# A change to a kernel

A Trainium2 kernel in raw Bass. Each change is traced through the code before it is run; then its result is given, and at the end why.

## The inputs

From the reference program:

~~~python
kernel_name = 'mk_conv_preact_d4_conv_nhwc256_r4_08f536'
~~~

The reference program's inputs, by name, type and shape:

~~~text
x: float32 [8, 16, 16, 64]
L0_conv_weight: float32 [144, 16, 16]
L0_conv_bias: float32 [16, 16]
L0_conv_gamma: float32 [16]
L0_conv_beta: float32 [16]
L0_conv_alpha: float32 [1]
L1_conv_Wq: float32 [64, 64]
L1_conv_Wk: float32 [64, 64]
L1_conv_Wv: float32 [64, 64]
L1_conv_w_lr: float32 [64]
L1_conv_w_forget: float32 [64]
L1_conv_w_eta: float32 [64]
L1_conv_w1_0: float32 [64, 128]
L1_conv_w2_0: float32 [128, 64]
L1_conv_w1_1: float32 [64, 128]
L1_conv_w2_1: float32 [128, 64]
L2_conv_W_qkv: float32 [192, 64]
L3_conv_in_w: float32 [64, 192]
L3_conv_in_b: float32 [192]
L3_conv_out_w: float32 [64, 64]
L3_conv_out_b: float32 [64]
L3_conv_gamma: float32 [64]
L3_conv_beta: float32 [64]
~~~

## The kernel

This version passes the check below. Parts that the changes do not touch are left out, as marked.

~~~python
from contextlib import ExitStack
import numpy as np
import concourse.bass as bass
from concourse import mybir
F32 = mybir.dt.float32
BF16 = mybir.dt.bfloat16
ALU = mybir.AluOpType
ACT = mybir.ActivationFunctionType
AX_X = mybir.AxisListType.X
B, H, W, C = 8, 16, 16, 64
BH, J = 2, 4
HW = H * W
POS = J * HW
NT = 2 * POS
P = 128
E1 = 128
NS = H
TOK = B * W
NK = 9
PADW = H + 6
NHD = 8
BANK = 512
GEPS = 1e-5
GC = 0.044715
GS = float(np.sqrt(2.0 / np.pi))
EXP_PARTS = ((0, 4), (4, NK))
NORM_BANK = (7, 7, 5)
UP_BANKS = ((0, 1, 3, 7), (0, 1, 2, 3))
POOL_SET = {"zero": 1, "inv512": 2, "xpad": 3, "bd": 5, "kv": 7, "scan": 11}
ROWS_HIDDEN = (0, 2)
GRAD_SCALE = 2.0 / (W * C)
MAX_LR = 0.1
CONST_COLS = {}
def _const_layout():
    at = 0
    for name, width in (("ident", P), ("pair_half", P), ("sum16", P), ("ones64", P), ("dup64", P),
                        ("center", C), ("center_t", P), ("half_sel", 2 * P), ("tok_sel", J * P), ("gate_scale", 2),
                        ("eps", 1), ("head_sum", 2 * 32)):
        CONST_COLS[name] = (at, at + width)
        at += width
    return at
NCONST = _const_layout()
PARAM_COLS = {}
def _param_layout():
    at = 0
    for name, width in (("conv_bias", 2), ("conv_gamma", 2), ("conv_beta", 2), ("conv_alpha", 1), ("wk", P), ("wv", P),
                        ("wq", P), ("gates", 6), ("mats_e", 2 * C), ("w1_0", E1), ("w1_1", E1), ("attn_q", P),
                        ("attn_k", P), ("attn_v", P), ("scan_w", 3 * P), ("scan_b", 3), ("out_w", P), ("out_b", 1),
                        ("ln_gamma", 1), ("ln_beta", 1)):
        PARAM_COLS[name] = (at, at + width)
        at += width
    return at
NPARAM = _param_layout()
def conv_attn_scan_kernel(nc, xs_d, band_d, const_d, param_d, out_d):
    ctx = ExitStack()
    with ctx:
        def sb(name, shape):
            return ctx.enter_context(nc.sbuf_tensor(name, shape, F32))
        sems = {}
        def sem(name):
            if name not in sems:
                sems[name] = ctx.enter_context(nc.semaphore(name))
            return sems[name]
        ps = ctx.enter_context(nc.psum_tensor("ps", [P, 8, BANK], F32))
        psf = ps[:, :, :].rearrange("p b n -> p (b n)")
        const = sb("const_sb", [P, NCONST])
        param = sb("param_sb", [P, NPARAM])
        def cst(name, rows=P):
            a, b = CONST_COLS[name]
            return const[0:rows, a:b]
        def par(name):
            a, b = PARAM_COLS[name]
            return param[:, a:b]
        ident = cst("ident")
        def carve(arena):
            at = [0]
            def take(*dims):
                n = int(np.prod(dims))
                flat = arena[:, at[0]:at[0] + n]
                at[0] += n
                if len(dims) == 1:
                    return flat
                names = "abc"[:len(dims)]
                return flat.rearrange(f"p ({' '.join(names)}) -> p {' '.join(names)}", **dict(zip(names, dims)))
            return take
        arena_conv = sb("arena_conv", [P, 1536 + 1056 + 2048])
        arena_mem = sb("arena_mem", [P, 3 * 512 * 3 + 512 * 6])
        arena_att = sb("arena_att", [P, 2 * J * PADW * PADW + 2 * POS + NK * P + 2 * P])
        conv_cols, mem_cols, att_cols = carve(arena_conv), carve(arena_mem), carve(arena_att)
        xs = sb("xs_sb", [P, 2, BANK])
# ... lines 91 to 103 left out
        xc = sb("xc", [P, POS])
        xn = sb("xn", [P, POS])
        nst = sb("nst", [P, J, 6])
        nmv = sb("nmv", [P, J, 2])
# ... lines 108 to 159 left out
        aq = kraw
        kpad = att_cols(J, PADW, PADW)
        vpad = att_cols(J, PADW, PADW)
        prod2 = att_cols(2, POS)
        mx = att_cols(P)
        att = att_cols(NK, P)
        rs = att_cols(P)
        attx = (qraw, qt)
        ex = silu_ex[:, 0:NK * P]
        acc = hf
        prod = (prod2[:, 0], prod2[:, 1], uf[:, 0:POS], uf[:, POS:2 * POS])
        def momentum(m, pairs=slice(0, J)):
            return ps[:, pairs, P * m:P * m + P]
        def by_pair(buf):
            return buf.rearrange("p (j n) -> p j n", n=P)
        th1 = ps[:, 4, P:2 * P]
        def acc_half(i):
            return slice(i * POS // 2, (i + 1) * POS // 2)
        ROW = W * (H + 1)
# ... lines 179 to 200 left out
        NWC = 4
        def seq_w(buf, lo, hi):
            return buf[:, :].rearrange("p (b w s) -> p b s w", w=W, s=H + 1)[:, lo:hi, 1:H + 1, :]
        def seq_b(buf, n):
            return buf[:, :].rearrange("p (w h s) -> p s h w", w=W, h=H)[:, 1 + 2 * n:3 + 2 * n]
        def seqs_b(buf, wc):
            n = W // NWC * H * (B + 1)
            return buf[:, wc * n:(wc + 1) * n]
        def bhw(ap, n=B):
            return ap.rearrange("p (b h w) -> p b h w", b=n, h=H)
        def shifted(buf, n):
            dy, dx = 3 * (n // 3), 3 * (n % 3)
            return buf[:, :, dy:dy + H, dx:dx + W]
        block = ctx.enter_context(nc.Block())
        @block.sync
        def _(sp):
            sp.dma_start(xs[:, :, :], xs_d).then_inc(sem("x_in"), 16)
            sp.dma_start(const[:, :], const_d).then_inc(sem("const_in"), 16)
            sp.dma_start(band[:, :], band_d).then_inc(sem("band_in"), 16)
            sp.dma_start(param[:, :], param_d).then_inc(sem("param_in"), 16)
            for q, half_ready in enumerate(("xo_ready", "xo_last")):
                sp.wait_ge(sem(half_ready), 1)
                sp.dma_start(out_d[:, q, :, :], xo[:, q, :, :]).then_inc(sem("out_done"), 16)
            sp.wait_ge(sem("out_done"), 32)
        @block.gpsimd
        def _(pool):
# ... lines 227 to 230 left out
            pool.memset(v_neg[:, :], 0.0).then_inc(sem("pool_set"), 1)
            pool.memset(kpad[:, :, :, :], 0.0).then_inc(sem("pool_set"), 1)
            pool.memset(vpad[:, :, :, :], 0.0).then_inc(sem("pool_set"), 1)
            pool.wait_ge(sem("coef_ready"), 1)
            pool.sem_inc(sem("pool_past"), 1)
            with pool.Fori(0, NS) as t:
                def kept_hidden(m, new):
                    pool.wait_ge(sem(new), t + 1)
                    pool.sem_inc(sem("pool_past"), 1)
                    pool.tensor_tensor(qe[:, m, :].rearrange("p (b d) -> p b d", b=8),
                                       we[:, m, :].rearrange("p (b d) -> p b d", b=8),
                                       keep_e[:, bass.ts(t, 8)].unsqueeze(2).broadcast_to([P, 8, C]),
                                       ALU.mult).then_inc(sem("kept_" + new), 1)
                def kept_channels(kept, w, new, count):
                    pool.wait_ge(sem(new), count)
                    pool.sem_inc(sem("pool_past"), 1)
                    pool.tensor_tensor(by_pair(kept), by_pair(w), keep_d[:, bass.ts(t, J)].unsqueeze(2).broadcast_to([P, J, E1]),
                                       ALU.mult).then_inc(sem("kept_" + new), 1)
                def slope_factor(i, squared, ready, done):
                    pool.wait_ge(sem(squared), t + 1)
                    pool.sem_inc(sem("pool_past"), 1)
                    pool.tensor_scalar(z_e[:, i, :], z_sq[:, i, :], 6.0 * GC * GS, 2.0 * GS, ALU.mult, ALU.add).then_inc(sem("pool_link"), 1)
                    pool.wait_ge(sem(ready), t + 1)
                    pool.wait_ge(sem("pool_link"), 5 * t + 2 * i + 1)
                    pool.tensor_tensor(z_f[:, i, :], z_e[:, i, :], act_u[:, i, :], ALU.mult).then_inc(sem("pool_link"), 1)
                    pool.wait_ge(sem("pool_link"), 5 * t + 2 * i + 2)
                    pool.sem_inc(sem("pool_past"), 1)
                    pool.tensor_scalar(z_g[:, i, :], z_f[:, i, :], 1.0, -1.0, ALU.mult, ALU.add).then_inc(sem(done), 1)
                slope_factor(0, "z0_sq", "u0_ready", "factor0")
                slope_factor(1, "z1_sq", "u1_ready", "factor1")
                pool.wait_ge(sem("tanh0"), t + 1)
                pool.sem_inc(sem("pool_past"), 1)
                pool.tensor_scalar(z_t0[:, 1, :], z_t0[:, 0, :], 1.0, -1.0, ALU.mult, ALU.add).then_inc(sem("pool_link"), 1)
                pool.wait_ge(sem("factor0"), t + 1)
                pool.wait_ge(sem("pool_link"), 5 * t + 5)
                pool.tensor_tensor(z_p[:, 0, :], z_t0[:, 1, :], z_g[:, 0, :], ALU.mult).then_inc(sem("slope0"), 1)
                kept_channels(q10, w10, "w10_new", t + 1)
                kept_hidden(0, "w20_new")
                kept_channels(qe[:, 1, :], w11, "w11_new", t + 1)
                kept_hidden(2, "w21_new")
            def separators(buf, length):
                pool.memset(buf[:, :].rearrange("p (n s) -> p n s", s=length + 1)[:, :, 0], 0.0).then_inc(sem("pool_set"), 1)
            pool.wait_ge(sem("hf_done"), 2)
            separators(lam, H)
            separators(inp, H)
            for n in range(1, NK, 2):
                pool.wait_ge(sem("pv_ready"), n + 1)
                if n > 1:
                    pool.wait_ge(sem("odd_sum"), n // 2)
                pool.tensor_tensor(prod[0], prod[0], prod[1 + n // 2 % 2], ALU.add).then_inc(sem("odd_sum"), 1)
            pool.wait_ge(sem("pv_ready"), NK + 1)
            pool.tensor_tensor(xc[:, acc_half(0)], acc[:, acc_half(0)], xc[:, acc_half(0)], ALU.add).then_inc(sem("x3_ready"), 1)
            pool.wait_ge(sem("pv_ready"), NK + 2)
            separators(lam_b, B)
            separators(inp_b, B)
            def scan_input(n):
                pool.wait_ge(sem("silu"), n + 1)
                pool.wait_ge(sem("lam_ready"), 2 * n + 2)
                pool.tensor_tensor(seq_w(inp, 2 * n, 2 * n + 2), bhw(rest)[:, 2 * n:2 * n + 2], bhw(silu)[:, 2 * n:2 * n + 2],
                                   ALU.mult).then_inc(sem("inp_ready"), 1)
            def both_along_h(n):
                cols = slice(2 * n * ROW, 2 * (n + 1) * ROW)
                pool.wait_ge(sem("scan_w"), n + 1)
                pool.tensor_tensor(sw[:, cols], sw[:, cols], rw[:, cols], ALU.add).then_inc(sem("pool_sum"), 1)
            for n in range(3):
                scan_input(n)
            both_along_h(0)
            scan_input(3)
            for n in range(1, 4):
                both_along_h(n)
            for wc in range(NWC - 2):
                pool.wait_ge(sem("scan_b"), wc + 1)
                pool.tensor_tensor(seqs_b(fb, wc), seqs_b(fb, wc), seqs_b(rb, wc), ALU.add).then_inc(sem("pool_sum"), 1)
# ... lines 304 to 306 left out
        def _(act):
# ... lines 308 to 322 left out
            for n in (1, 0):
                if n == 0:
                    act.wait_ge(sem("bn_part"), 2)
                act.activation(xc[:, n * BANK:(n + 1) * BANK], ps[:, 2 + n, :], ACT.Copy).then_inc(sem("x1_ready"), 1)
            act.wait_ge(sem("nvar"), 1)
            act.activation(nsm[:, 2, :], nsm[:, 1, :], ACT.Sqrt, bias=cst("eps")).then_inc(sem("nstd"), 1)
            act.preload_act_table_set("gelu_apprx_tanh_and_others")
            act.wait_ge(sem("gate_done"), 1)
            act.activation(gates[:, :], psf[0:6, 0:POS], ACT.Tanh, scale=0.5).then_inc(sem("gate_sig"), 1)
            act.wait_ge(sem("kq_done"), 1)
            act.activation(sq[:, :, :], ps[:, 2:4, :], ACT.Square).then_inc(sem("kq_sq"), 1)
            act.preload_act_table_set("sqrt_and_others")
            act.activation(kraw[:, :], psf[:, 2 * BANK:4 * BANK], ACT.Copy).then_inc(sem("kraw"), 1)
            act.wait_ge(sem("kq_sum"), 1)
            act.activation(k_inv[:, :], ps[:, 0, 0:2 * J * BH], ACT.Sqrt).then_inc(sem("kq_norm"), 1)
# ... lines 338 to 341 left out
            for b2 in range(BH):
                act.activation(v_neg[:, :].rearrange("p (t j g w) -> p g t j w", t=NS, j=J, g=BH)[64 * b2:64 * b2 + 64, b2],
                               psf[64 * b2:64 * b2 + 64, 6 * BANK:8 * BANK].rearrange("p (j t w) -> p t j w", j=J, t=NS),
                               ACT.Copy, scale=-1.0).then_inc(sem("v_ready"), 1)
            act.activation(qraw[:, :], psf[:, 4 * BANK:6 * BANK], ACT.Copy).then_inc(sem("qraw"), 1)
            act.wait_ge(sem("kq_sum"), 2)
            act.activation(q_inv[:, :], ps[:, 0, 2 * J * BH:4 * J * BH], ACT.Sqrt).then_inc(sem("kq_norm"), 1)
            act.preload_act_table_set("gelu_apprx_tanh_and_others")
            act.wait_ge(sem("kbd_ready"), 1)
            act.activation(k_now[:, :], k_all[:, 0:P], ACT.Copy).then_inc(sem("k_now"), 1)
            with act.Fori(0, NS) as t:
                def hidden(i, done, ready, squared):
                    act.wait_ge(sem(done), t + 1)
                    act.activation(act_u[:, i, :], ps[:, 4, P * i:P * i + P], ACT.Gelu_apprx_tanh).then_inc(sem(ready), 1)
                    act.activation(z_sq[:, i, :], ps[:, 4, P * i:P * i + P], ACT.Square).then_inc(sem(squared), 1)
                def tanh(i, out, y, th):
                    act.wait_ge(sem(y), t + 1)
                    act.activation(out, z_y[:, i, :], ACT.Tanh, scale=GS * GC).then_inc(sem(th), 1)
                def turned(bank, m, tp, cp, scale=1.0):
                    act.wait_ge(sem(tp), t + 1)
                    act.activation(we[:, 1, :] if m == 1 else wd[:, m, :], ps[:, bank, :], ACT.Copy, scale=scale).then_inc(sem(cp), 1)
                def evicted(out, bank, col, done, ready):
                    act.wait_ge(sem(done), t + 1)
                    act.activation(out, ps[:, bank, col:col + P], ACT.Copy).then_inc(sem(ready), 1)
                hidden(0, "z0_done", "u0_ready", "z0_sq")
                evicted(h1bd[:, :], 5, 0, "h1_ps", "h1_ready")
                turned(6, 1, "w11_tp", "w11_e")
                hidden(1, "z1_done", "u1_ready", "z1_sq")
                turned(7, 2, "w21_tp", "w21_d", -0.5)
                evicted(rbd[:, :], 5, 0, "h2_ps", "r_ready")
                tanh(1, th1, "y1", "tanh1")
                tanh(0, z_t0[:, 0, :], "y0", "tanh0")
                turned(6, 0, "w20_tp", "w20_d", -0.5)
                act.wait_ge(sem("lr_tp"), t + 1)
                act.activation(tok_lr[:, :, :], ps[:, 7, :].rearrange("p (s n) -> p s n", s=4), ACT.Copy,
                               scale=lrn[:, bass.ds(t, 1)]).then_inc(sem("tok_lr"), 1)
                evicted(dhbd[:, :], 4, 3 * P, "dh1_ps", "dh1_ready")
                act.wait_ge(sem("raw_tp"), t + 1)
                act.activation(tok_raw[:, 0:3, :], ps[:, 6, 0:3 * P].rearrange("p (s n) -> p s n", s=3), ACT.Copy)\
                   .then_inc(sem("tok_raw"), 1)
                evicted(dh_tok[:, :], 7, 0, "dh1_tp", "dh_tok")
                act.activation(k_now[:, :], k_all[:, bass.ds(t * P + P, P)], ACT.Copy).then_inc(sem("k_now"), 1)
            act.wait_ge(sem("wm_tp"), 1)
            act.activation(w10m[:, :], ps[:, 6, 0:E1], ACT.Copy, scale=1.0 / B).then_inc(sem("wm_ready"), 1)
            for i in range(2):
                for n in range(4):
                    act.wait_ge(sem("zf_done"), 4 * i + n + 1)
                    act.activation(uf[:, n * BANK:(n + 1) * BANK], ps[:, UP_BANKS[i][n], :], ACT.Gelu_apprx_tanh).then_inc(sem("uf_ready"), 1)
                if i == 0:
                    act.wait_ge(sem("wm_tp"), 2)
                    act.activation(w11m[:, :], ps[:, 6, 0:E1], ACT.Copy, scale=1.0 / B).then_inc(sem("wm_ready"), 1)
            act.wait_ge(sem("nvar"), 2)
            act.activation(nsm[:, 2, :], nsm[:, 1, :], ACT.Sqrt, bias=cst("eps")).then_inc(sem("nstd"), 1)
            act.wait_ge(sem("pool_set"), POOL_SET["kv"])
            act.wait_ge(sem("aqkv_done"), 3)
            act.activation(vpad[:, :, 3:3 + H, 3:3 + W], bhw(psf[:, 4 * BANK:6 * BANK], J), ACT.Copy).then_inc(sem("av_ready"), 1)
            dph_scale = float((C // NHD) ** -0.5)
            for half, (first, end) in enumerate(EXP_PARTS):
                act.wait_ge(sem("sub_ready"), half + 1)
                act.activation(ex[:, first * P:end * P], att[:, first:end, :].rearrange("p k n -> p (k n)"), ACT.Exp,
                               scale=dph_scale).then_inc(sem("exp_done"), 1)
            def spread_heads(n, slot):
                if n >= 2:
                    act.wait_ge(sem("att_tp"), n - 1)
                act.activation(attx[n % 2][:, :].rearrange("p (h d) -> p h d", d=C // NHD),
                               psf[:, 6 * BANK + slot * P:6 * BANK + (slot + 1) * P].unsqueeze(2).broadcast_to([P, P, C // NHD]),
                               ACT.Copy).then_inc(sem("attx_ready"), 1)
            for n in range(NK + 1):
                if n in (0, 4, 8):
                    act.wait_ge(sem("p_tp"), n // 4 + 1)
                spread_heads(n, n % 8)
            act.wait_ge(sem("nvar"), 3)
            act.activation(nsm[:, 2, :], nsm[:, 1, :], ACT.Sqrt, bias=cst("eps")).then_inc(sem("nstd"), 1)
            act.preload_act_table_set("sigmoid_and_others")
            act.wait_ge(sem("pool_set"), POOL_SET["scan"])
            for n in range(4):
                act.wait_ge(sem("feat_done"), 2 * n + 1)
                act.activation(seq_w(lam, 2 * n, 2 * n + 2), bhw(ps[:, n, :], 2), ACT.Sigmoid, bias=par("scan_b")[:, 0:1])\
                   .then_inc(sem("lam_ready"), 1)
                if n == 0:
                    act.wait_ge(sem("cm_ready"), 1)
                act.wait_ge(sem("feat_done"), 2 * n + 2)
                act.activation(sig_i[:, n * BANK:(n + 1) * BANK], ps[:, 4 + n, :], ACT.Sigmoid, bias=par("scan_b")[:, 1:2])\
                   .then_inc(sem("sig_ready"), 1)
                act.activation(rest[:, n * BANK:(n + 1) * BANK], ps[:, n, :], ACT.Sigmoid, scale=-1.0, bias=forget_neg[:, :])\
                   .then_inc(sem("lam_ready"), 1)
                act.activation(seq_b(lam_b, n), bhw(ps[:, n, :], 2), ACT.Sigmoid, bias=par("scan_b")[:, 0:1])\
                   .then_inc(sem("lam_b"), 1)
            for n in range(4):
                act.wait_ge(sem("inp_ready"), n + 1)
                act.activation(seq_b(inp_b, n), seq_w(inp, 2 * n, 2 * n + 2), ACT.Copy).then_inc(sem("inp_b"), 1)
            for n in range(4):
                act.wait_ge(sem("feat_done"), 8 + n + 1)
                act.activation(og[:, n * BANK:(n + 1) * BANK], ps[:, n, :], ACT.Sigmoid, bias=par("scan_b")[:, 2:3])\
                   .then_inc(sem("og_ready"), 1)
            act.preload_act_table_set("sqrt_and_others")
            def root(q):
                act.wait_ge(sem("yvar"), 2 * q + 2)
                act.activation(yv[:, q * B:(q + 1) * B], yv[:, q * B:(q + 1) * B], ACT.Sqrt, scale=1.0 / C, bias=cst("eps"))\
                   .then_inc(sem("ystd"), 1)
# ... lines 442 to 449 left out
        def _(dve):
            linked = [0]
            def link(ins):
                linked[0] += 1
                ins.then_inc(sem("dve_link"), 1)
                dve.wait_ge(sem("dve_link"), linked[0])
            dve.wait_ge(sem("gsum0"), 1)
            dve.tensor_reduce(gst[:, 0, :], ps[:, 0, :].rearrange("p (g k) -> p g k", k=2), AX_X, ALU.add)
            link(dve.tensor_reduce(gst[:, 1, :], ps[:, 1, :].rearrange("p (g k) -> p g k", k=2), AX_X, ALU.add))
            link(dve.tensor_tensor(gst[:, 2, :], gst[:, 0, :], gst[:, 0, :], ALU.mult))
            dve.tensor_tensor(gst[:, 2, :], gst[:, 1, :], gst[:, 2, :], ALU.subtract).then_inc(sem("gvar0"), 1)
            def group_cols(row):
                return gst[:, row, :].rearrange("p (b g) -> p b g", b=B).unsqueeze(3).broadcast_to([P, B, C // 2, 2])
            def inner(q):
                return xpad[:, q, :, 1:C + 1].rearrange("p b (g k) -> p b g k", k=2)
            dve.wait_ge(sem("pool_set"), POOL_SET["xpad"])
            def less_mean(q):
                return dve.tensor_tensor(inner(q), xs[:, q, :].rearrange("p (b g k) -> p b g k", b=B, k=2), group_cols(0), ALU.subtract)
            less_mean(0)
            dve.wait_ge(sem("gstd0"), 1)
            link(dve.reciprocal(gst[:, 3, :], gst[:, 3, :]))
            for q in range(2):
                if q == 1:
# ... lines 473 to 479 left out
            mean, var = cmv[:, :, 0], cmv[:, :, 1]
            link(dve.tensor_tensor(csum[:, 0, :], mean, par("conv_bias"), ALU.add))
            link(dve.tensor_tensor(csum[:, 1, :], csum[:, 0, :], csum[:, 0, :], ALU.mult))
            dve.tensor_tensor(csum[:, 1, :], csum[:, 1, :], var, ALU.add).then_inc(sem("csum"), 1)
# ... lines 484 to 487 left out
            dve.wait_ge(sem("cstd"), 1)
            link(dve.reciprocal(csm[:, 2, :], csm[:, 2, :]))
            link(dve.tensor_tensor(csm[:, 4, :], csm[:, 2, :], par("conv_gamma"), ALU.mult))
            link(dve.tensor_tensor(csm[:, 3, :], par("conv_bias"), csm[:, 0, :], ALU.subtract))
            link(dve.tensor_tensor(csm[:, 3, :], csm[:, 3, :], csm[:, 4, :], ALU.mult))
            link(dve.tensor_tensor(csm[:, 5, :], csm[:, 3, :], par("conv_beta"), ALU.add))
            dve.tensor_scalar(alpha_n[:, :], par("conv_alpha"), -1.0, None, ALU.mult)
            dve.tensor_scalar(csm[:, 6:8, :], csm[:, 4:6, :], -1.0, None, ALU.mult).then_inc(sem("caff"), 1)
            for m in range(2):
# ... lines 497 to 501 left out
            def group_norm(n):
                for j in (2, 3, 0, 1) if n == 2 else range(J):
                    if n == 2 and j == 0:
                        dve.wait_ge(sem("x3_ready"), 1)
                    src = xc
                    if n == 0:
                        if j == 0:
                            dve.wait_ge(sem("x1_tp"), 1)
                        if j == 2:
                            dve.wait_ge(sem("x1_ready"), 1)
                        src = psf[:, 2 * BANK:4 * BANK]
                    dve.bn_stats(nst[:, j, :], src[:, j * HW:(j + 1) * HW]).then_inc(sem("bn_part"), 1)
                if n == 0:
# ... lines 515 to 526 left out
                dve.wait_ge(sem("nstd"), n + 1)
                link(dve.reciprocal(nsm[:, 5, :], nsm[:, 2, :]))
                for j in range(J):
                    dve.tensor_scalar(xn[:, j * HW:(j + 1) * HW], xc[:, j * HW:(j + 1) * HW], nsm[:, 0, j:j + 1],
                                      nsm[:, 5, j:j + 1], ALU.subtract, ALU.mult).then_inc(sem("xn_ready"), 1)
            group_norm(0)
            for n, buf, done in ((0, we[:, 0, :], "w20_new"), (1, qe[:, 2, :], "kept_w21_new")):
                dve.tensor_copy(buf.rearrange("p (b d) -> p b d", b=8),
                                par("mats_e")[:, n * C:(n + 1) * C].unsqueeze(1).broadcast_to([P, 8, C])).then_inc(sem(done), 1)
            dve.tensor_copy(by_pair(w11), par("w1_1").unsqueeze(1).broadcast_to([P, J, E1])).then_inc(sem("w11_new"), 1)
            dve.tensor_copy(by_pair(w10), par("w1_0").unsqueeze(1).broadcast_to([P, J, E1])).then_inc(sem("w10_new"), 1)
            dve.wait_ge(sem("gate_sig"), 1)
            link(dve.tensor_reduce(gsum[:, :], gates[:, :].rearrange("p (n w) -> p n w", w=W), AX_X, ALU.add))
            dve.tensor_scalar(vals[:, :], gsum[:, :], cst("gate_scale", 6)[:, 0:1], cst("gate_scale", 6)[:, 1:2], ALU.mult, ALU.add)\
               .then_inc(sem("vals"), 1)
            dve.wait_ge(sem("kq_norm"), 1)
            link(dve.tensor_scalar(k_inv[:, :], k_inv[:, :], 1e-12, None, ALU.max))
            link(dve.reciprocal(k_inv[:, :], k_inv[:, :]))
            dve.tensor_copy(nrm[:, :].rearrange("p (n c) -> p n c", c=C),
                            k_inv[:, :].unsqueeze(2).broadcast_to([P, 2 * J * BH, C])).then_inc(sem("k_spread"), 1)
# ... lines 547 to 549 left out
            for b2 in range(BH):
                s = slice(64 * b2, 64 * b2 + 64)
                last = dve.tensor_tensor(kbd[:, :].rearrange("p (t j g w) -> p g t j w", t=NS, j=J, g=BH)[s, b2],
                                         kraw[s, :].rearrange("p (j t w) -> p t j w", j=J, t=NS),
                                         psf[s, 2 * BANK:4 * BANK].rearrange("p (j t w) -> p t j w", j=J, t=NS), ALU.mult)
            last.then_inc(sem("kbd_ready"), 1)
            dve.wait_ge(sem("coef_ps"), 1)
# ... lines 557 to 564 left out
            link(dve.tensor_scalar(q_inv[:, :], q_inv[:, :], 1e-12, None, ALU.max))
            link(dve.reciprocal(q_inv[:, :], q_inv[:, :]))
            dve.tensor_copy(hf[:, :].rearrange("p (n c) -> p n c", c=C),
                            q_inv[:, :].unsqueeze(2).broadcast_to([P, 2 * J * BH, C])).then_inc(sem("q_spread"), 1)
            dve.wait_ge(sem("coef_ready"), 1)
            dve.wait_ge(sem("g21"), 1)
            def updated(m, new, grad, count):
                dve.wait_ge(sem(grad), count)
                dve.wait_ge(sem("kept_" + new), count)
                dve.tensor_tensor(by_pair(w11 if m == 1 else we[:, m, :]), momentum(m), by_pair(qe[:, m, :]), ALU.add)\
                   .then_inc(sem(new), 1)
            def updated_w10(count):
                dve.wait_ge(sem("g10"), count)
                dve.wait_ge(sem("kept_w10_new"), count)
                dve.tensor_tensor(by_pair(w10), momentum(3), by_pair(q10), ALU.add).then_inc(sem("w10_new"), 1)
            with dve.Fori(0, NS) as t:
                def mom_scale(m):
                    v = momentum(m)
                    if m in ROWS_HIDDEN:
                        v = v.rearrange("p j (g d) -> p j g d", d=C)
                        eta = eta_e[:, bass.ts(t, 8)].rearrange("p (j g) -> p j g", j=J).unsqueeze(3).broadcast_to([P, J, BH, C])
                    else:
                        eta = eta_d[:, bass.ts(t, J)].unsqueeze(2).broadcast_to([P, J, E1])
                    dve.tensor_tensor(v, v, eta, ALU.mult).then_inc(sem("scaled"), 1)
                def arg(i, squared, y):
                    dve.wait_ge(sem(squared), t + 1)
                    dve.scalar_tensor_tensor(z_y[:, i, :], z_sq[:, i, :], 1.0 / GC, ps[:, 4, P * i:P * i + P], ALU.add, ALU.mult)\
                       .then_inc(sem(y), 1)
# ... lines 593 to 614 left out
            dve.wait_ge(sem("inv_tp"), 2)
            dve.tensor_tensor(qt[:, :], qraw[:, :], psf[:, 4 * BANK:6 * BANK], ALU.mult).then_inc(sem("qt_ready"), 1)
            dve.wait_ge(sem("w20_new"), NS + 1)
            link(dve.tensor_reduce(wms[:, 0, :], we[:, 0, :].rearrange("p (b d) -> p d b", b=8), AX_X, ALU.add))
            dve.tensor_scalar(wme[:, 0, :], wms[:, 0, :], 1.0 / B, None, ALU.mult).then_inc(sem("wm_sum"), 1)
            dve.wait_ge(sem("w21_new"), NS + 1)
            link(dve.tensor_reduce(wms[:, 2, :], we[:, 2, :].rearrange("p (b d) -> p d b", b=8), AX_X, ALU.add))
            dve.tensor_scalar(wme[:, 2, :], wms[:, 2, :], 1.0 / B, None, ALU.mult).then_inc(sem("wm_sum"), 1)
            dve.wait_ge(sem("hf_done"), 1)
            dve.tensor_tensor(hf[:, :], psf[:, 4 * BANK:6 * BANK], qt[:, :], ALU.add).then_inc(sem("hf_ready"), 1)
            dve.wait_ge(sem("hf_ready"), 1)
            link(dve.tensor_tensor(xh[:, :], xc[:, :], hf[:, :], ALU.add))
            dve.wait_ge(sem("hf_done"), 2)
            link(dve.tensor_tensor(xc[:, :], psf[:, 6 * BANK:8 * BANK], xh[:, :], ALU.add))
            group_norm(1)
            dve.tensor_scalar(wout[0:C, :], par("out_w")[0:C, 0:C], par("ln_gamma")[0:C], None, ALU.mult).then_inc(sem("wout"), 1)
            dve.wait_ge(sem("pool_set"), POOL_SET["kv"] - 1)
            dve.wait_ge(sem("aqkv_done"), 1)
            dve.tensor_copy(kpad[:, :, 3:3 + H, 3:3 + W], bhw(psf[:, 2 * BANK:4 * BANK], J)).then_inc(sem("ak_ready"), 1)
            dve.wait_ge(sem("ak_ready"), 1)
            dve.wait_ge(sem("aqkv_done"), 2)
            def gate_chunk(wc):
                n = W // NWC
                dve.wait_ge(sem("og_ready"), 4)
                dve.wait_ge(sem("sum_done"), wc + 1)
                dve.tensor_tensor(bhw(tot)[:, :, :, wc * n:(wc + 1) * n],
                                  ps[:, 4 + wc, :].rearrange("p (b w h) -> p b h w", b=B, w=n),
                                  bhw(og[:, :])[:, :, :, wc * n:(wc + 1) * n], ALU.mult).then_inc(sem("tot_ready"), 1)
            for n in range(NK):
                if n >= 4:
                    dve.wait_ge(sem("qk_sum"), n - 3)
                dve.tensor_tensor(bhw(prod[n % 4], J), bhw(psf[:, 0:2 * BANK], J), shifted(kpad, n), ALU.mult).then_inc(sem("qk_dve"), 1)
            scores = psf[:, 2 * BANK:2 * BANK + NK * P].rearrange("p (k n) -> p k n", k=NK)
            dve.wait_ge(sem("qk_sum"), NK)
            link(dve.tensor_reduce(mx[:, :], scores.rearrange("p k n -> p n k"), AX_X, ALU.max))
            for first, end in EXP_PARTS:
                dve.tensor_tensor(att[:, first:end, :], scores[:, first:end, :],
                                  mx[:, :].unsqueeze(1).broadcast_to([P, end - first, P]), ALU.subtract).then_inc(sem("sub_ready"), 1)
            dve.wait_ge(sem("av_ready"), 1)
            def att_cols_of(n):
                return psf[:, n % 3 * 2 * BANK:(n % 3 + 1) * 2 * BANK]
            def times_v(n):
                dve.wait_ge(sem("att_tp"), n + 1)
                if n >= 5 and n % 2:
                    dve.wait_ge(sem("odd_sum"), n // 2 - 1)
                if n >= 6 and n % 2 == 0:
                    dve.wait_ge(sem("even_sum"), n // 2 - 2)
                out = prod[1 + n // 2 % 2] if n % 2 else acc if n == 2 else prod[3] if n else prod[0]
                dve.tensor_tensor(bhw(out, J), bhw(att_cols_of(n), J), shifted(vpad, n), ALU.mult).then_inc(sem("pv_ready"), 1)
            def add_even(n):
                dve.wait_ge(sem("pv_ready"), n + 1)
                if n > 4:
                    dve.wait_ge(sem("even_sum"), n // 2 - 2)
                dve.tensor_tensor(acc[:, :], acc[:, :], prod[3], ALU.add).then_inc(sem("even_sum"), 1)
            for n in range(NK):
                times_v(n)
                if n == 1:
                    dve.wait_ge(sem("exp_done"), 2)
                    link(dve.tensor_reduce(rs[:, :], ex.rearrange("p (k n) -> p n k", k=NK), AX_X, ALU.add))
                    dve.reciprocal(rs[:, :], rs[:, :]).then_inc(sem("att_ready"), 1)
                if n in (5, 7):
                    add_even(n - 1)
            add_even(NK - 1)
            dve.wait_ge(sem("even_sum"), 3)
            dve.wait_ge(sem("odd_sum"), NK // 2)
            link(dve.tensor_tensor(acc[:, :], acc[:, :], prod[0], ALU.add))
            dve.wait_ge(sem("att_tp"), NK + 1)
            for half in (acc_half(0), acc_half(1)):
                dve.tensor_tensor(acc[:, half], acc[:, half], att_cols_of(NK)[:, half], ALU.mult).then_inc(sem("pv_ready"), 1)
            dve.wait_ge(sem("pv_ready"), NK + 2)
            link(dve.tensor_tensor(xc[:, acc_half(1)], acc[:, acc_half(1)], xc[:, acc_half(1)], ALU.add))
            group_norm(2)
            dve.wait_ge(sem("xrow_tp"), 1)
            dve.tensor_scalar(forget_neg[:, :], par("scan_b")[:, 0:1], -1.0, None, ALU.mult)
            dve.tensor_copy(cm[:, 0:C], cst("center"))
            dve.tensor_copy(cm[:, C:2 * C], ps[:, 4, 0:C])
            dve.tensor_copy(bout[:, :], ps[:, 4, C:2 * C]).then_inc(sem("cm_ready"), 1)
            dve.wait_ge(sem("cm_ready"), 1)
            dve.tensor_tensor(xrow[:, :, :, :].rearrange("p q j (g c) -> p (q j g) c", c=C),
                              psf[:, 6 * BANK:8 * BANK].rearrange("p (n c) -> p n c", c=C),
                              bout[:, :].unsqueeze(1).broadcast_to([P, 16, C]), ALU.add).then_inc(sem("xrow_ready"), 1)
            def silu_chunk(n):
                cols = slice(n * BANK, (n + 1) * BANK)
                dve.wait_ge(sem("sig_ready"), n + 1)
                dve.scalar_tensor_tensor(silu[:, cols], ps[:, 4 + n, :], par("scan_b")[:, 1:2], sig_i[:, cols], ALU.add, ALU.mult)\
                   .then_inc(sem("silu"), 1)
            def scan_along_h(n):
                rows = slice(2 * n * ROW, 2 * (n + 1) * ROW)
                dve.wait_ge(sem("lam_ready"), 2 * n + 1)
                dve.wait_ge(sem("inp_ready"), n + 1)
                dve.tensor_tensor_scan(sw[:, rows], lam[:, rows], inp[:, rows], 0.0, ALU.mult, ALU.add)
                dve.tensor_tensor_scan(rw[:, rows][:, ::-1], lam[:, rows][:, ::-1], inp[:, rows][:, ::-1], 0.0, ALU.mult, ALU.add)\
                   .then_inc(sem("scan_w"), 1)
# ... lines 708 to 723 left out
            for q in range(2):
                for n in (2 * q, 2 * q + 1):
                    dve.wait_ge(sem("ysq"), n + 1)
                    dve.tensor_reduce(yv[:, 4 * n:4 * n + 4], ysq[:, n * 4 * C:(n + 1) * 4 * C].rearrange("p (i c) -> p i c", c=C),
                                      AX_X, ALU.add).then_inc(sem("yvar"), 1)
                dve.wait_ge(sem("ystd"), q + 1)
                link(dve.reciprocal(yv[:, q * B:(q + 1) * B], yv[:, q * B:(q + 1) * B]))
                o = xo[:, q, :, :].rearrange("p j (g c) -> p g j c", g=BH)
                pr = psf[:, 2 * q * BANK:(2 * q + 2) * BANK].rearrange("p (g j s c) -> p s g j c", g=BH, j=J, s=2)[:, 1]
                rstd = yv[:, q * B:(q + 1) * B].rearrange("p (g j) -> p g j", g=BH).unsqueeze(3).broadcast_to([P, BH, J, C])
                dve.tensor_tensor(o, pr, rstd, ALU.mult).then_inc(sem("scaled_out"), 1)
# ... lines 735 to 737 left out
        def _(pe):
            def keep_warm(bank, n):
                for _ in range(n):
                    pe.matmul(ps[:, bank, :], zero_bf[:, 0:P], zero_bf[:, :], start=True, stop=True)
            def fill(bank, col, n, times=1):
                for _ in range(times):
                    pe.matmul(ps[:, bank, col:col + n], zero_bf[:, 0:P], zero_bf[:, 0:n], start=True, stop=True, skip_group_check=True)
# ... lines 745 to 770 left out
            for q in range(2):
                pe.wait_ge(sem("x1_rows"), q + 1)
                for j in range(J):
                    col = 2 * BANK + j * HW + q * P
                    mm = pe.transpose(psf[:, col:col + P], xs[:, q, j * P:(j + 1) * P], ident)
            mm.then_inc(sem("x1_tp"), 1)
            keep_warm(0, 8)
            def norm_group(n):
                pe.wait_ge(sem("npart"), n + 1)
                pe.matmul(ps[:, NORM_BANK[n], 0:2 * J], cst("pair_half"), nsm[:, 6:8, :].rearrange("p s j -> p (s j)"), start=True, stop=True)\
                  .then_inc(sem("ngroup"), 1)
# ... lines 782 to 784 left out
            def normalised(n, half):
                pe.wait_ge(sem("xn_ready"), n * J + (half + 1) * J // 2)
            def project(bank, w, src, norm=None):
                for n in range(2):
                    if norm is not None:
                        normalised(norm, n)
                    mm = pe.matmul(ps[:, bank + n, :], w, src[:, n * BANK:(n + 1) * BANK], start=True, stop=True)
                return mm
# ... lines 793 to 795 left out
            mm.then_inc(sem("gate_done"), 1)
            project(2, par("wk"), xn).then_inc(sem("kq_done"), 1)
            project(4, par("wq"), xn).then_inc(sem("kq_done"), 1)
            pe.wait_ge(sem("gate_sig"), 1)
            def square_sums(col, rows=range(2 * J)):
                for i in rows:
                    mm = pe.matmul(ps[:, 0, col + BH * i:col + BH * i + BH], sq[:, i // J, (i % J) * P:(i % J + 1) * P],
                                   cst("ones64")[:, 0:P:64], start=True, stop=True)
                return mm
            def turn_all(at, src):
                for i in range(2 * J):
                    mm = pe.transpose(psf[:, at * BANK + i * P:at * BANK + (i + 1) * P], src[:, i * P:(i + 1) * P], ident)
                return mm
            pe.wait_ge(sem("kq_sq"), 1)
            square_sums(0).then_inc(sem("kq_sum"), 1)
            project(6, par("wv"), xn).then_inc(sem("v_done"), 1)
            pe.wait_ge(sem("kraw"), 1)
            pe.wait_ge(sem("k_spread"), 1)
# ... lines 814 to 840 left out
            with pe.Fori(0, NS) as t:
                def by_halves(bank, col, w, x):
                    for j in range(J):
                        for h in range(2):
                            mm = pe.matmul(ps[64 * h:64 * h + 64, bank, col + 32 * j:col + 32 * j + 32],
                                           w[:, P * j + 64 * h:P * j + 64 * h + 64], x[:, 32 * j:32 * j + 32], start=True, stop=True)
                    return mm
                def by_image(bank, col, w, x):
                    for j in range(J):
                        for g in range(BH):
                            n = 32 * j + W * g
                            mm = pe.matmul(ps[64 * g:64 * g + 64, bank, col + n:col + n + W], w[:, P * j + 64 * g:P * j + 64 * g + 64],
                                           x[:, n:n + W], start=False, stop=True, skip_group_check=True)
                    return mm
                def plus(bank, col, x, start):
                    pe.matmul(ps[:, bank, col:col + P], ident, x, start=start, stop=False, skip_group_check=True)
                def turn(bank, col, x):
                    return pe.transpose(ps[:, bank, col:col + P], x, ident)
                def turn_weights(bank, w):
                    for j in range(J):
                        mm = turn(bank, P * j, w[:, P * j:P * j + P])
                    return mm
                def gradient(m, left, right):
                    for j in range(J):
                        mm = pe.matmul(ps[:, j, P * m:P * m + P], left[32 * j:32 * j + 32, :], right[32 * j:32 * j + 32, :],
                                       start=False, stop=False, skip_group_check=True)
                    return mm
# ... lines 868 to 920 left out
            def mean_of_images(w):
                for j in range(J):
                    mm = pe.matmul(ps[:, 6, 0:E1], cst("dup64"), w[:, j * E1:(j + 1) * E1], start=(j == 0), stop=(j == J - 1))
                return mm
# ... lines 925 to 929 left out
            def up(w, src, i):
                for n in range(4):
                    bh, half = n // 2, n % 2
                    if i:
                        pe.wait_ge(sem("uf_ready"), 4 * i)
                    pe.matmul(ps[:, UP_BANKS[i][n], :], w[64 * bh:64 * bh + 64, :], src[64 * bh:64 * bh + 64, half * BANK:(half + 1) * BANK],
                              start=True, stop=True).then_inc(sem("zf_done"), 1)
            def down(w, bank, i):
                for n in range(4):
                    bh, half = n // 2, n % 2
                    pe.wait_ge(sem("uf_ready"), 4 * i + n + 1)
                    mm = pe.matmul(ps[64 * bh:64 * bh + 64, bank + half, :], w, uf[:, n * BANK:(n + 1) * BANK], start=True, stop=True)
                mm.then_inc(sem("hf_done"), 1)
            pe.wait_ge(sem("w11_new"), NS + 1)
            pe.wait_ge(sem("w20_new"), NS + 1)
            pe.wait_ge(sem("w21_new"), NS + 1)
            up(w10m, qt, 0)
            mean_of_images(w11).then_inc(sem("wm_tp"), 1)
            pe.wait_ge(sem("wm_sum"), 1)
            down(wme[:, 0, :], 4, 0)
            pe.wait_ge(sem("wm_sum"), 2)
            pe.wait_ge(sem("wm_ready"), 2)
            keep_warm(7, 5)
            pe.wait_ge(sem("hf_ready"), 1)
            up(w11m, hf, 1)
            down(wme[:, 2, :], 6, 1)
            keep_warm(0, 14)
            norm_group(1)
            keep_warm(0, 5)
            project(2, par("attn_k"), xn, 1).then_inc(sem("aqkv_done"), 1)
            project(0, par("attn_q"), xn).then_inc(sem("aqkv_done"), 1)
            project(4, par("attn_v"), xn).then_inc(sem("aqkv_done"), 1)
            for n in range(NK):
                if n == NK - 1:
                    pe.wait_ge(sem("av_ready"), 1)
                pe.wait_ge(sem("qk_dve"), n + 1)
                for half in range(2):
                    for i in range(J):
                        mm = pe.matmul(psf[32 * i:32 * i + 32, 2 * BANK + n * P:2 * BANK + (n + 1) * P],
                                       cst("head_sum")[:, 32 * half:32 * half + 32], prod[n % 4][:, (2 * i + half) * P:(2 * i + half + 1) * P],
                                       start=(half == 0), stop=(half == 1))
                mm.then_inc(sem("qk_sum"), 1)
            def turn_probs(slot, src):
                return pe.transpose(psf[:, 6 * BANK + slot * P:6 * BANK + (slot + 1) * P], src, ident)
            keep_warm(6, 7)
            for half, (first, end) in enumerate(EXP_PARTS):
                pe.wait_ge(sem("exp_done"), half + 1)
                for n in range(first, min(end, 8)):
                    mm = turn_probs(n, ex[:, n * P:(n + 1) * P])
                mm.then_inc(sem("p_tp"), 1)
            for n in range(NK + 1):
                if n >= 3:
                    pe.wait_ge(sem("pv_ready"), n - 2)
                pe.wait_ge(sem("attx_ready"), n + 1)
                turn_all(n % 3 * 2, attx[n % 2]).then_inc(sem("att_tp"), 1)
                if n == 4:
                    pe.wait_ge(sem("att_ready"), 1)
                    turn_probs(0, ex[:, 8 * P:9 * P])
                    turn_probs(1, rs[:, :]).then_inc(sem("p_tp"), 1)
            pe.wait_ge(sem("pv_ready"), NK)
            keep_warm(6, 16)
            pe.wait_ge(sem("x3_ready"), 1)
            keep_warm(6, 8)
            norm_group(2)
            for q in range(2):
                for j in range(J):
                    col = 6 * BANK + (q * J + j) * P
                    pe.transpose(psf[:, col:col + P], xc[:, j * HW + q * P:j * HW + (q + 1) * P], ident)
            pe.wait_ge(sem("wout"), 1)
            pe.matmul(ps[:, 4, 0:C], cst("center_t", C), wout[0:C, :], start=True, stop=True)
            pe.matmul(ps[:, 4, C:2 * C], par("ln_beta")[0:C].broadcast_to([C, P]), par("out_w")[0:C, 0:C], start=True, stop=False)
            pe.matmul(ps[:, 4, C:2 * C], par("out_b")[0:C].broadcast_to([C, P]), cst("ident", C)[:, 0:C], start=False, stop=True)\
              .then_inc(sem("xrow_tp"), 1)
            keep_warm(0, 5)
            def feature(f, n, bank):
                bh, half = n // 2, n % 2
                pe.matmul(ps[:, bank, :], par("scan_w")[64 * bh:64 * bh + 64, f * P:(f + 1) * P],
                          xn[64 * bh:64 * bh + 64, half * BANK:(half + 1) * BANK], start=True, stop=True).then_inc(sem("feat_done"), 1)
            for n in range(4):
                if n < 2:
                    normalised(2, n)
                feature(0, n, n)
                if n == 0:
# ... lines 1013 to 1027 left out
            for bp in range(B // 2):
                pe.wait_ge(sem("pool_sum"), bp + 1)
                for wc in range(NWC):
                    pe.matmul(ps[:, 4 + wc, bp * BANK // 4:(bp + 1) * BANK // 4], ident,
                              sw[:, :].rearrange("p (b w s) -> p b w s", b=B, w=W)[:, 2 * bp:2 * bp + 2, wc * n:(wc + 1) * n, 1:],
                              start=False, stop=False)
            for wc in range(NWC):
                if wc < NWC - 2:
                    pe.wait_ge(sem("pool_sum"), B // 2 + wc + 1)
                else:
                    pe.wait_ge(sem("sb_ready"), wc - (NWC - 2) + 1)
                pe.matmul(ps[:, 4 + wc, :], ident, seqs_b(fb, wc).rearrange("p (n s) -> p s n", s=B + 1)[:, 1:, :],
                          start=False, stop=True).then_inc(sem("sum_done"), 1)
            pe.wait_ge(sem("og_ready"), 4)
            pe.wait_ge(sem("tot_ready"), NWC)
            for q in range(2):
                for b in range(B):
                    i = q * B + b
                    mm = pe.matmul(psf[:, i * P:(i + 1) * P], tot[:, (2 * b + q) * P:(2 * b + q + 1) * P], cm[:, :], start=True, stop=True)
                    if b % 4 == 3:
                        mm.then_inc(sem("out_mm"), 1)
def _constants():
    c = np.zeros((P, NCONST), np.float32)
    def put(name, value):
        a, b = CONST_COLS[name]
        v = np.asarray(value, np.float32).reshape(-1, b - a)
        c[:v.shape[0], a:b] = v
    i = np.arange(P)
    put("ident", np.eye(P))
    put("pair_half", 0.5 * (i[:, None] // 2 == i[None] // 2))
    put("sum16", (i[:, None] // 16 == i[None] // 16) / 16.0)
# ... lines 1059 to 1081 left out
def _block_diag(m):
    out = np.zeros((2 * m.shape[0], 2 * m.shape[1]), np.float32)
    out[:m.shape[0], :m.shape[1]] = m
    out[m.shape[0]:, m.shape[1]:] = m
    return out
def kernel(x, L0_conv_weight, L0_conv_bias, L0_conv_gamma, L0_conv_beta, L0_conv_alpha, L1_conv_Wq, L1_conv_Wk, L1_conv_Wv,
# ... lines 1088 to 1099 left out
    def put(name, value):
        a, b = PARAM_COLS[name]
        blk[:, a:b] = np.asarray(value).reshape(P, b - a)
    def rows16(v):
        return np.repeat(np.asarray(v).reshape(2, 8), 16, axis=1).T
    def twice(m):
        return np.concatenate([np.asarray(m)] * 2, axis=0)
# ... lines 1107 to 1131 left out
    args = [nc.dram_tensor(n, a.shape, F32, kind="ExternalInput").ap() for n, a in arrays.items()]
    out = nc.dram_tensor("out", (P, 2, J, P), F32, kind="ExternalOutput").ap()
# ... lines 1134 to 1138 left out
~~~

## The check

Each version is built for the chip and then run in the instruction-level simulator with its race detector on. The run must end, and the outputs must be finite and agree with the reference within bounds. A version can fail by a data race, a semaphore race, a deadlock, NaN or inf, wrong values, a read of memory that it has not written, or a refusal by the build. The simulator fills memory that was never written with NaN and refuses most reads of bytes that still belong to an earlier tile.

## Change 1, to the kernel above

~~~diff
--- before.py
+++ after.py
@@ -26,6 +26,8 @@
 EXP_PARTS = ((0, 4), (4, NK))
 NORM_BANK = (7, 7, 5)
 UP_BANKS = ((0, 1, 3, 7), (0, 1, 2, 3))
+POOL_QK = (3, 7)
+DVE_QK = (0, 1, 2, 4, 5, 6, 8)
 POOL_SET = {"zero": 1, "inv512": 2, "xpad": 3, "bd": 5, "kv": 7, "scan": 11}
 ROWS_HIDDEN = (0, 2)
 GRAD_SCALE = 2.0 / (W * C)
@@ -273,6 +275,12 @@
             pool.wait_ge(sem("hf_done"), 2)
             separators(lam, H)
             separators(inp, H)
+            for n in POOL_QK:
+                pool.wait_ge(sem("ak_ready"), 1)
+                pool.wait_ge(sem("q_sbuf"), 1)
+                if n > 3:
+                    pool.wait_ge(sem("qk_sum"), n - 3)
+                pool.tensor_tensor(bhw(prod[3], J), bhw(attx[0], J), shifted(kpad, n), ALU.mult).then_inc(sem("qk_pool"), 1)
             for n in range(1, NK, 2):
                 pool.wait_ge(sem("pv_ready"), n + 1)
                 if n > 1:
@@ -394,6 +402,8 @@
             act.activation(nsm[:, 2, :], nsm[:, 1, :], ACT.Sqrt, bias=cst("eps")).then_inc(sem("nstd"), 1)
             act.wait_ge(sem("pool_set"), POOL_SET["kv"])
             act.wait_ge(sem("aqkv_done"), 3)
+            act.activation(attx[0][:, :], psf[:, 6 * BANK:8 * BANK], ACT.Copy).then_inc(sem("q_sbuf"), 1)
+            act.wait_ge(sem("aqkv_done"), 4)
             act.activation(vpad[:, :, 3:3 + H, 3:3 + W], bhw(psf[:, 4 * BANK:6 * BANK], J), ACT.Copy).then_inc(sem("av_ready"), 1)
             dph_scale = float((C // NHD) ** -0.5)
             for half, (first, end) in enumerate(EXP_PARTS):
@@ -640,7 +650,7 @@
                 dve.tensor_tensor(bhw(tot)[:, :, :, wc * n:(wc + 1) * n],
                                   ps[:, 4 + wc, :].rearrange("p (b w h) -> p b h w", b=B, w=n),
                                   bhw(og[:, :])[:, :, :, wc * n:(wc + 1) * n], ALU.mult).then_inc(sem("tot_ready"), 1)
-            for n in range(NK):
+            for n in DVE_QK:
                 if n >= 4:
                     dve.wait_ge(sem("qk_sum"), n - 3)
                 dve.tensor_tensor(bhw(prod[n % 4], J), bhw(psf[:, 0:2 * BANK], J), shifted(kpad, n), ALU.mult).then_inc(sem("qk_dve"), 1)
@@ -668,10 +678,9 @@
                 dve.tensor_tensor(acc[:, :], acc[:, :], prod[3], ALU.add).then_inc(sem("even_sum"), 1)
             for n in range(NK):
                 times_v(n)
-                if n == 1:
-                    dve.wait_ge(sem("exp_done"), 2)
-                    link(dve.tensor_reduce(rs[:, :], ex.rearrange("p (k n) -> p n k", k=NK), AX_X, ALU.add))
-                    dve.reciprocal(rs[:, :], rs[:, :]).then_inc(sem("att_ready"), 1)
+                if n == 4:
+                    dve.wait_ge(sem("p_total"), 1)
+                    dve.reciprocal(rs[:, :], psf[:, 6 * BANK + P:6 * BANK + 2 * P]).then_inc(sem("att_ready"), 1)
                 if n in (5, 7):
                     add_even(n - 1)
             add_even(NK - 1)
@@ -958,11 +967,16 @@
             keep_warm(0, 5)
             project(2, par("attn_k"), xn, 1).then_inc(sem("aqkv_done"), 1)
             project(0, par("attn_q"), xn).then_inc(sem("aqkv_done"), 1)
-            project(4, par("attn_v"), xn).then_inc(sem("aqkv_done"), 1)
+            project(6, par("attn_q"), xn).then_inc(sem("aqkv_done"), 1)
             for n in range(NK):
+                if n == 2:
+                    project(4, par("attn_v"), xn).then_inc(sem("aqkv_done"), 1)
                 if n == NK - 1:
                     pe.wait_ge(sem("av_ready"), 1)
-                pe.wait_ge(sem("qk_dve"), n + 1)
+                if n in POOL_QK:
+                    pe.wait_ge(sem("qk_pool"), POOL_QK.index(n) + 1)
+                else:
+                    pe.wait_ge(sem("qk_dve"), DVE_QK.index(n) + 1)
                 for half in range(2):
                     for i in range(J):
                         mm = pe.matmul(psf[32 * i:32 * i + 32, 2 * BANK + n * P:2 * BANK + (n + 1) * P],
@@ -982,7 +996,12 @@
                     pe.wait_ge(sem("pv_ready"), n - 2)
                 pe.wait_ge(sem("attx_ready"), n + 1)
                 turn_all(n % 3 * 2, attx[n % 2]).then_inc(sem("att_tp"), 1)
-                if n == 4:
+                if n == 3:
+                    for k in range(NK):
+                        mm = pe.matmul(psf[:, 6 * BANK + P:6 * BANK + 2 * P], ident, ex[:, k * P:(k + 1) * P],
+                                       start=(k == 0), stop=(k == NK - 1))
+                    mm.then_inc(sem("p_total"), 1)
+                if n == 6:
                     pe.wait_ge(sem("att_ready"), 1)
                     turn_probs(0, ex[:, 8 * P:9 * P])
                     turn_probs(1, rs[:, :]).then_inc(sem("p_tp"), 1)
~~~

### Trace

1. The hunks in order.
 - Constants: `POOL_QK = (3, 7)`, `DVE_QK` the other seven.
 - Pool: two score products into `prod[3]` from `attx[0]` and `kpad`; waits `ak_ready`, `q_sbuf`, `qk_sum`; increments `qk_pool`.
 - ACT: copies banks 6-7 into `attx[0]`, increments `q_sbuf`; the v eviction now waits `aqkv_done` 4.
 - DVE: score loop over `DVE_QK`; the row-sum reduce at n == 1 is gone; the reciprocal reads PSUM bank 6 columns 128-255 at n == 4, after `p_total`.
 - PE: a second q projection into banks 6-7; v projection moved to n == 2; waits split between `qk_pool` and `qk_dve`.
 - PE: nine matmuls sum `ex` into bank 6 columns 128-255 at n == 3; the last two probability transposes move from n == 4 to n == 6.

2. New Pool operands. `attx[0]` is `qraw`, SBUF, 1024 columns; `kpad` and `prod[3]` (`uf[:, POS:2 * POS]`) are SBUF. The Trainium skill's PSUM page bars GpSimd from PSUM, and the copy to `attx[0]` respects that. The views are [P, 4, 16, 16] on all three, and the multiply is elementwise, so it is legal.

3. Who fills `attx[0]`? ACT waits `aqkv_done` 3. PE's increments are now k = 1, q in banks 0-1 = 2, q in banks 6-7 = 3, v = 4. DVE's waits for 1 and 2 still mean k and the first q. ACT's 3 means the copy of q, and 4 means v. All four come from PE matmuls, which finish in program order, so no different increment meets a wait.

4. Is `qraw` free that early? Its last named reader is DVE's `qt` product, before the `qt` use in `up`, long before `xn_ready`, which the projections wait for through `normalised(1, n)`. Could it alias something live only now? The allocation of `qraw` is left out, but `kpad`, `vpad`, `prod2`, `mx`, `att`, `rs` together take 2·J·PADW² + 2·POS + NK·P + 2·P, the whole of `arena_att`, so `qraw` is not among them. `xn` and `xc` have their own `sb`. `ex`, `acc` and the products are live beside `attx` in the later loop already. No overlap is visible.

5. Are banks 6-7 free for `project(6, ...)`? The earlier occupants are `down(..., 6, 1)`, read by DVE into `xc`, and the norm partial in bank 7 (`NORM_BANK[1]`). Lines of `group_norm` are partly left out, but `xn` is computed from those statistics, and PE has waited `xn_ready` 8 before project(0) ends. The linked `xc` update reads banks 6-7 before that. Closed.

6. Later PE writes to bank 6: `keep_warm(6, 7)` after the score loop. Could it meet ACT's copy from banks 6-7? PE at n = 3 waited `qk_pool` 1; Pool's product waited `q_sbuf` 1, which the ACT copy itself increments. Ordered.

7. Score loop by hand.
 - n = 0, 1, 2: DVE makes `qk_dve` 1, 2, 3; PE waits `DVE_QK.index(n) + 1` = 1, 2, 3.
 - At n = 2 PE first writes v into banks 4-5; scores 0-3 sit in bank 2, 4-7 in bank 3.
 - n = 3: PE waits `qk_pool` 1, reads `prod[3]`.
 - n = 4: DVE waited `qk_sum` 1, so `prod[0]` is free; PE waits `qk_dve` 4.
 - n = 5, 6: counts 5, 6 after `qk_sum` 2, 3.
 - n = 7: Pool waits `qk_sum` 4, meaning PE finished n = 3 on `prod[3]`; PE waits `qk_pool` 2.
 - n = 8: DVE waits `qk_sum` 5, PE waits `qk_dve` 7 and `av_ready`.
 Score 8 lands in bank 4 where v was; `av_ready` follows ACT's read, which waited `aqkv_done` 4, posted at n = 2. No cycle.

8. First use of `prod[3]` by Pool: is `uf` still read by PE? Pool waited `hf_done` 2, which the last `down` matmul increments, so all of its reads are finished. `kpad`: the DVE copy waited on Pool's memset (`POOL_SET["kv"] - 1` = 6), and Pool waits `ak_ready`. Both border and interior are ordered before the read, across Q7 cores too.

9. Reuse afterwards. ACT rewrites `attx[0]` in `spread_heads(0)` after `p_tp` 1, which follows `exp_done`, `sub_ready`, `qk_sum` 9, and so `qk_pool` 2. DVE writes `prod[3]` in `times_v(4)` after `att_tp` 5, later still. Pool's odd loop starts at `pv_ready` 2, which comes after its own two products, so Pool's new place in line blocks nobody.

10. The sum on PE. Slots 0-3 of the transposed probabilities fill bank 6, slots 4-7 bank 7. At n = 3 PE waited `attx_ready` 4, so ACT has completed spreads 0-3, the only reads of bank 6. Does writing slot 1 collide with ACT? ACT's spreads 4-7 read bank 7; a different bank. `start=(k == 0)` clears bank 6's bits, and the PSUM page says data elsewhere stays; the slots are dead anyway, and nothing else writes the bank during the nine matmuls. Both `exp_done` waits precede, so all nine blocks of `ex` exist. ident.T @ ex[k] is ex[k], hence the same [128, 128] sum.

11. The reciprocal. DVE waits `p_total` 1, reads bank 6, writes `rs`, posts `att_ready`. Between, PE runs turn_all for n = 4, 5, 6 into banks 2-3, 4-5, 0-1, never bank 6. `turn_probs(0)` and `(1)` come only after `att_ready`. ACT's spread 8, the next bank 6 read, waits `p_tp` 3, posted after them. No pair meets on bank 6. One PSUM input for a VectorE instruction is allowed.

12. Is there a cycle at n == 6? PE needs `pv_ready` 4, `attx_ready` 7, then `att_ready`. DVE reaches the reciprocal after `times_v(4)`, which needs `att_tp` 5 from PE's n = 4, already past. ACT's spread 6 needs `att_tp` 5, and spread 8 needs `att_tp` 7 plus `p_tp` 3, both posted by PE at n = 6 with no need of spread 8. PE's n = 7 needs spread 7 (`att_tp` 6) and `pv_ready` 5, which `times_v(4)` posts. It runs on.

13. The removed block: its wait on `exp_done` 2 guarded only the reduce of `ex`; `times_v` waits `att_tp`, which implies it. The dropped `link` only lowers a counter kept by the builder code, so later link values stay consistent.

14. Weighing: no fault was found. The riskiest new access is the row sum written over slot 1 of bank 6 beside ACT's spreads; `pe.wait_ge(sem("attx_ready"), n + 1)` at n = 3 closes it, and `att_ready` closes the DVE read. The residual risk lies in the unseen allocation of `qraw`. The forecast is a pass.

Verdict before the run: it passes the check (chance of passing: 89 in 100).

### Result

The version passed the check. It also gave the right result on a Trainium2 chip.

## Why change 1 passed

A near version failed with a data race:

~~~text
PsumBankConflict: PSUM bank conflict (core 0): Activation READ(ps) and the earlier DVE READ(ps) both use PSUM bank 0, partitions 0-31, and nothing orders them: the earlier instruction is DVE instruction #309 and engine Activation is only synchronized with DVE instructions through #304.
Prior Instruction I-628 : DVE TensorTensor out=[dt.float32@uf_set:[[2048, 128], [1, 1024]]] in=[dt.float32@ps_set:[[4096, 128], [1, 1024]], dt.float32@arena_att_set+6:[[7328, 128], [484, 4], [22, 16], [1, 16]]] op=AluOpType.mult  update:S[qk_dve]++1
[cut]
~~~

From that version to this one:

~~~diff
--- before.py
+++ after.py
@@ -277,5 +277,5 @@
             separators(inp, H)
             for n in POOL_QK:
-                pool.wait_ge(sem("k_padded"), 1)
+                pool.wait_ge(sem("ak_ready"), 1)
                 pool.wait_ge(sem("q_sbuf"), 1)
                 if n > 3:
@@ -402,7 +402,7 @@
             act.activation(nsm[:, 2, :], nsm[:, 1, :], ACT.Sqrt, bias=cst("eps")).then_inc(sem("nstd"), 1)
             act.wait_ge(sem("pool_set"), POOL_SET["kv"])
-            act.wait_ge(sem("aqkv_done"), 2)
-            act.activation(attx[0][:, :], psf[:, 0:2 * BANK], ACT.Copy).then_inc(sem("q_sbuf"), 1)
             act.wait_ge(sem("aqkv_done"), 3)
+            act.activation(attx[0][:, :], psf[:, 6 * BANK:8 * BANK], ACT.Copy).then_inc(sem("q_sbuf"), 1)
+            act.wait_ge(sem("aqkv_done"), 4)
             act.activation(vpad[:, :, 3:3 + H, 3:3 + W], bhw(psf[:, 4 * BANK:6 * BANK], J), ACT.Copy).then_inc(sem("av_ready"), 1)
             dph_scale = float((C // NHD) ** -0.5)
@@ -968,6 +968,8 @@
             project(2, par("attn_k"), xn, 1).then_inc(sem("aqkv_done"), 1)
             project(0, par("attn_q"), xn).then_inc(sem("aqkv_done"), 1)
-            project(4, par("attn_v"), xn).then_inc(sem("aqkv_done"), 1)
+            project(6, par("attn_q"), xn).then_inc(sem("aqkv_done"), 1)
             for n in range(NK):
+                if n == 2:
+                    project(4, par("attn_v"), xn).then_inc(sem("aqkv_done"), 1)
                 if n == NK - 1:
                     pe.wait_ge(sem("av_ready"), 1)
~~~

The tightest place is the copy of q that ACT makes for Pool, because DVE reads q in PSUM banks 0-1 for the whole score loop. In this version `project(6, par("attn_q"), xn)` computes q a second time, and ACT reads `psf[:, 6 * BANK:8 * BANK]` after `aqkv_done` 3. DVE keeps `psf[:, 0:2 * BANK]`. The two engines use different banks, so they need no order between them.

The near version had ACT read `psf[:, 0:2 * BANK]` after `aqkv_done` 2. The message names ACT's read of `ps` in bank 0 and DVE instruction #309, and says ACT was synchronized with DVE only through #304. Instruction #309 writes `uf` from offset 0 and reads `arena_att` at +6, which fits the product for n = 2 (dy 0, dx 6).

The deciding rule stands in the message and on the Trainium skill's PSUM page: two engines on one bank and quadrant collide, reads against reads included.

PE's later writes to bank 6 follow the copy through `q_sbuf` and `qk_pool`. Score 8 enters bank 4 only after `av_ready`, whose ACT read waits for `aqkv_done` 4, posted at n = 2.

The trace in hindsight. Steps 3 and 6 decide it: the source is banks 6-7, and PE's rewrite follows `qk_pool`. No step puts ACT's copy against DVE's reads of banks 0-1, the collision of the near version, and step 14 ranks the row sum as riskiest instead.

Step 10 is false in "the only reads of bank 6": slot `n % 8` sends spreads 8 and 9 to bank 6 as well, and the reciprocal reads it. Step 11 supplies the reciprocal and spread 8, and `p_tp` 3 orders both spreads.

Step 4 rested on the left-out allocation of `qraw` and step 5 on left-out `group_norm` lines; the pass, on the chip too, settles both for this case.

To carry over. When another engine is given its own copy of a PSUM operand, check which engine still reads the source banks at that time: two unordered readers on one bank and quadrant collide, so the copy needs other banks or an order.
